# A change to a kernel

A Trainium2 kernel in raw Bass. Each change is traced through the code before it is run; then its result is given, and at the end why.

## The inputs

From the reference program:

~~~python
kernel_name = 'mk_gps_d2_gnn_r32_fb1e00'
~~~

The reference program's inputs, by name, type and shape:

~~~text
x: float32 [625, 512]
src: int32 [10000]
dst: int32 [10000]
L0_gnn_t0: float32 [1]
L0_gnn_mw1_0: float32 [512, 1024]
L0_gnn_mb1_0: float32 [1024]
L0_gnn_mlg_0: float32 [1024]
L0_gnn_mlb_0: float32 [1024]
L0_gnn_mw2_0: float32 [1024, 512]
L0_gnn_mb2_0: float32 [512]
L0_gnn_t1: float32 [1]
L0_gnn_mw1_1: float32 [512, 1024]
L0_gnn_mb1_1: float32 [1024]
L0_gnn_mlg_1: float32 [1024]
L0_gnn_mlb_1: float32 [1024]
L0_gnn_mw2_1: float32 [1024, 512]
L0_gnn_mb2_1: float32 [512]
L0_gnn_t2: float32 [1]
L0_gnn_mw1_2: float32 [512, 1024]
L0_gnn_mb1_2: float32 [1024]
L0_gnn_mlg_2: float32 [1024]
L0_gnn_mlb_2: float32 [1024]
L0_gnn_mw2_2: float32 [1024, 512]
L0_gnn_mb2_2: float32 [512]
L0_gnn_lng_1: float32 [512]
L0_gnn_lnb_1: float32 [512]
L0_gnn_lng_2: float32 [512]
L0_gnn_lnb_2: float32 [512]
L0_gnn_cw: float32 [1536, 512]
L0_gnn_cb: float32 [512]
L0_mix_qkv_w: float32 [512, 1536]
L0_mix_qkv_b: float32 [1536]
L0_mix_ln_g: float32 [512]
L0_mix_ln_b: float32 [512]
L0_mix_out_w: float32 [512, 512]
L0_mix_out_b: float32 [512]
L0_ffn_Wg: float32 [512, 8]
L0_ffn_W1: float32 [8, 512, 64]
L0_ffn_b1: float32 [8, 64]
L0_ffn_W2: float32 [8, 64, 512]
L0_ffn_b2: float32 [8, 512]
L1_gnn_W_e: float32 [8, 512, 64]
L1_gnn_W_r: float32 [8, 512, 64]
L1_gnn_a: float32 [8, 320]
L1_mix_W_qkv: float32 [1536, 512]
L1_mix_b_qkv: float32 [1536]
L1_mix_W_out: float32 [512, 512]
L1_mix_b_out: float32 [512]
L1_ffn_Wg: float32 [512, 8]
L1_ffn_bg: float32 [8]
L1_ffn_W1: float32 [8, 512, 64]
L1_ffn_b1: float32 [8, 64]
L1_ffn_W2: float32 [8, 64, 512]
L1_ffn_b2: float32 [8, 512]
L1_ffn_Ws1: float32 [512, 64]
L1_ffn_bs1: float32 [64]
L1_ffn_Ws2: float32 [64, 512]
L1_ffn_bs2: float32 [512]
~~~

## The kernel

This version passes the check below. Parts that the changes do not touch are left out, as marked.

~~~python
from contextlib import ExitStack
import concourse.bass as bass
from concourse import mybir
F32 = mybir.dt.float32
F16 = mybir.dt.float16
F32R = mybir.dt.float32r
I32 = mybir.dt.int32
U32 = mybir.dt.uint32
ALU = mybir.AluOpType
ACT = mybir.ActivationFunctionType
AX_X = mybir.AxisListType.X
RMAX = bass.bass_isa.ReduceOp.max
N, E, D = 625, 10000, 512
P = 125
NT = N // P
ET = E // P
KC = D // 128
HID = 2 * D
HC = HID // 128
# ... lines 20 to 26 stand in the diff
HEADROOM = 64.0
ARENA = 40500
HALF = 2 * ((N + 3) // 4)
PACK = 4096.0
CHUNKS = [(0, 3), (3, 6), (6, 10)]
LAG = 3
# ... lines 33 to 43 left out
COLS = [("mlg_0", HC), ("mlb_0", HC), ("mlg_1", HC), ("mlb_1", HC), ("mlg_2", HC), ("mlb_2", HC),
        ("ln_g", KC), ("ln_b", KC), ("q_b", KC), ("k_b", KC), ("a_prd", KC), ("a_difT", KC)]
# ... lines 46 to 53 left out
BESIDE_EDGES = ("kT", "qT", "v1", "kn", "ctx", "oT", "y1")
def psum_jobs():
    jobs = [(("xnT", 0, i), "act") for i in range(NT)]
    for i in range(NT):
        jobs += [(("qk", i), "dve"), (("v", i), "dve")]
    for l in range(LAYERS):
        for j in range(KC):
            jobs += [(("den", l, j), "dve"), (("num", l, j), "dve")]
        if l == 0:
            jobs += [(("kv",), "dve")]
            jobs += lagged(lambda i: [(("qfT", i), "act")], lambda i: [(("mo", i), "dve")],
                           lambda i: [(("moT", i), "act")], lambda i: [(("mw", i), "dve")])
        jobs += lagged(lambda i: [(("u", l, i), "dve")], lambda i: [(("gT", l, i), "act")],
                       lambda i: [(("y", l, i), "dve")])
        jobs += [(("yT", l, i), "act") for i in range(NT)]
        jobs += [(("cw", l, i), "dve") for i in range(NT)]
    jobs += [(("xnT", 1, i), "act") for i in range(NT)]
    jobs += [(("f0", i), "dve") for i in range(NT)]
    jobs += lagged(lambda i: [(("f0T", i), "act")], lambda i: [(("f0o", i), "dve")])
# ... lines 73 to 80 stand in the diff
    jobs += [(("oT", j), "act") for j in range(KC)]
    jobs += [(("y1", i), "dve") for i in range(NT)]
    for g in range(NT * H + LAG):
        if g < NT * H:
            jobs += [(("pair", g // H, g % H), "dve")]
        if g >= LAG:
            i, h = divmod(g - LAG, H)
            jobs += [(("exT", i, h), "act")]
            jobs += [(("att", i), "dve")] if h == H - 1 else []
    jobs += [(("xnT", 3, i), "act") for i in range(NT)]
    jobs += [(("f1", i), "dve") for i in range(NT)]
    jobs += lagged(lambda i: [(("f1T", i), "act")], lambda i: [(("f1o", i), "dve")])
    return jobs
# ... lines 94 to 100 left out
class PsumRing:
    SLOTS = 4
    def __init__(self, psum, filled, emptied):
        self.psum, self.filled_sem, self.emptied_sem = psum, filled, emptied
        self.place, self.nth, count = {}, [], {"act": 0, "dve": 0}
        self.at, self.before, last = [], [], {}
# ... lines 107 to 116 left out
    def claim(self, pe, name):
        before = self.before[self.place[name]]
        if before is not None:
            who, n = self.nth[before]
            pe.wait_ge(self.emptied_sem[who], n)
        return self.slot(name)
    def filled(self, last_matmul):
        last_matmul.then_inc(self.filled_sem, 1)
    def wait_filled(self, eng, name):
        eng.wait_ge(self.filled_sem, self.place[name] + 1)
        return self.slot(name)
    def emptied(self, last_read, name):
        last_read.then_inc(self.emptied_sem[self.nth[self.place[name]][0]], 1)
# ... lines 130 to 139 left out
    def wait(self, n=None):
        self.eng.wait_ge(self.sem, self.n if n is None else n)
def build_gps(nc, a, out):
    with ExitStack() as ctx:
        with nc.sbuf_tensor("arena", [128, ARENA], F32) as arena:
            pass
        rounded = {}
        for at, end, name in ((0, 13824, None), (13824, 18944, "ex_low"), (18944, 29184, None),
                              (29184, 34304, "high_0"), (34304, 39424, "high_1"),
                              (39424, ARENA, None)):
            rounded[name] = ctx.enter_context(
                nc.sbuf_tensor(name or f"beneath_{at}", [128, end - at], F32R))
# ... lines 152 to 154 left out
        def sig(name):
            if name not in signals:
                signals[name] = ctx.enter_context(nc.semaphore(name))
            return signals[name]
        ps = ctx.enter_context(nc.psum_tensor("ps", [128, 4096], F32))
        ring = PsumRing([ps[:, 1024 * s:1024 * (s + 1)] for s in range(4)], sig("psum_filled"),
                        {"act": sig("scalar_emptied"), "dve": sig("vector_emptied")})
        table = nc.dram_tensor("table", (N, TABLE), F32, kind="Internal").ap()
        pairs = nc.dram_tensor("pairs", (N * N, H), F32, kind="Internal").ap()
# ... lines 164 to 176 left out
        xnT = sb("xnT", [128, KC, N])
        def view(at, *shape, parts=128):
            n = 1
            for s in shape:
                n *= s
            v = arena[0:parts, at:at + n]
            if len(shape) == 2:
                v = v.rearrange("p (a b) -> p a b", a=shape[0])
            if len(shape) == 3:
                v = v.rearrange("p (a b c) -> p a b c", a=shape[0], b=shape[1])
            return v
# ... lines 188 to 193 left out
        def col(name, k, lo=0, hi=128):
            at = COL_AT[name][0] + k
            return cols[lo:hi, at:at + 1]
        def row(name, parts=P, lo=0, n=None):
            at, full = ROW_AT[name]
            n = n or full
            return a["rows"][at + lo:at + lo + n].partition_broadcast(parts)
# ... lines 201 to 212 left out
        xlT = view(23552, KC, N)
        ytmp = view(26052, D, parts=P)
        gT = view(26600, HC, N)
# ... lines 216 to 221 left out
        one_hot = view(20000, ONE_HOTS * N, parts=P).bitcast(F16) \
            .rearrange("p (k s n) -> p k s n", k=ONE_HOTS, s=2)
        iota16 = view(25000, 320, parts=P).bitcast(F16)[:, 0:N]
        fill = view(35540, N, parts=P)
        iotai = view(34304, N, parts=P)
        iota16z = view(35000, 256, parts=P).bitcast(F16)
        srcf = view(35300, ET, parts=P)
        dstf = view(35380, ET, parts=P)
        pairf = view(35460, ET, parts=P)
        dstm = view(36200, ET, parts=P)
        dstw = view(36280, ET, parts=P)
        above = view(36360, ET, parts=P)
# ... lines 234 to 256 left out
        fT = view(21504, 2, KC * P)
        wer = view(5000, KC, 2 * D)
        ar = view(9096, 4, D, parts=P)
        hr = view(11144, NT * TABLE, parts=P).rearrange("p (i c) -> p i c", i=NT)
        hea = view(13784, NT * H * (HD + 1) + WIDE - HD - 1, parts=P)
# ... lines 262 to 281 stand in the diff
        qT = view(0, KC, N)
        v1 = xn[:, :, :]
        wo1 = view(5000, KC, D)
        ctxb = view(2500, KC, 128)
        oT = view(27840, KC, N)
        v1r = view(3100, D, parts=P)
        b1or = view(3700, D, parts=P)
        DT = N * H
        pt = [view(18916 + DT * s, DT, parts=P) for s in range(2)]
        S = view(28916, H, N, parts=P)
        exTh = view(5700, H, N, parts=P)
        otmp = view(11200, D, parts=P)
        S_low = view(11800, 2, N, parts=P)
# ... lines 295 to 328 left out
        def _(sp):
            def load(dst, src, name):
                sp.dma_start(dst, src).then_inc(sig(name), 16)
            def w(name):
                return a[name].rearrange("(k p) n -> p k n", p=128)
            load(srci[:, :], a["src"].rearrange("(p t) -> p t", t=ET), "edges_loaded")
            load(dsti[:, :], a["dst"].rearrange("(p t) -> p t", t=ET), "edges_loaded")
# ... lines 336 to 341 left out
            sp.wait_ge(sig("fill_ready"), 1)
            for i in range(NT):
                load(pairs_by_src[i].rearrange("p (h d) -> p h d", h=H),
                     fill.unsqueeze(1).to_broadcast([P, H, N]), "pairs_filled")
            load(cw, w("cw")[:, 0:KC, :], "cw_loaded")
            ring.wait_emptied(sp, ("v", NT - 1))
# ... lines 348 to 350 left out
            ring.wait_emptied(sp, ("mw", NT - 1))
# ... lines 352 to 354 left out
            for l in range(1, LAYERS):
                ring.wait_emptied(sp, ("u", l - 1, NT - 1))
                load(w1, w(f"mw1_{l}"), "w1_loaded")
                load(b1r, row(f"mb1_{l}"), "b1_loaded")
                if l > 1:
                    sp.wait_ge(sig("xl_ready"), NT * (l - 1))
                load(lngr, row(f"lng_{l}"), "lng_loaded")
                load(lnbr, row(f"lnb_{l}"), "lng_loaded")
                ring.wait_emptied(sp, ("y", l - 1, NT - 1))
                load(w2, w(f"mw2_{l}"), "w2_loaded")
                load(b2r, row(f"mb2_{l}"), "b2_loaded")
                ring.wait_emptied(sp, ("cw", l - 1, NT - 1))
                load(cw, w("cw")[:, KC * l:KC * (l + 1), :], "cw_loaded")
            ring.wait_emptied(sp, ("u", LAYERS - 1, NT - 1))
            load(f0w1, w("f0_w1"), "f0_loaded")
            ring.wait_emptied(sp, ("num", LAYERS - 1, KC - 1))
            load(f0b1r, row("f0_b1"), "f0_loaded")
            ring.wait_emptied(sp, ("y", LAYERS - 1, NT - 1))
            load(f0w2, w("f0_w2"), "f0_loaded")
            load(f0b2, a["f0_b2"], "f0_loaded")
            ring.wait_emptied(sp, ("cw", LAYERS - 1, NT - 1))
            load(wer, w("w_er"), "gat_loaded")
            for n, name in enumerate(("a_abs", "a_src", "a_dst", "a_dif")):
                load(ar[:, n, :], row(name), "gat_loaded")
            ring.wait_emptied(sp, ("f0o", NT - 1))
            load(wqkv1, w("w_qkvT"), "mix1_loaded")
            load(v1r, row("v_b"), "mix1_loaded")
            load(b1or, row("b_out"), "mix1_loaded")
            for i in range(NT):
# ... lines 384 to 390 stand in the diff
                    ring.wait_emptied(sp, ("pair", i - 2, H - 1))
                load(pt[i % 2], pairs_by_src[i], f"pairs_loaded_{i % 2}")
                if i == 0:
                    load(f1w, w("f1_w"), "f1_loaded")
                    load(f1w2, w("f1_w2"), "f1_loaded")
                    load(f1w3, a["f1_w3"], "f1_loaded")
                    load(f1r, row("f1_b"), "f1_loaded")
            for i in range(NT):
                ring.wait_emptied(sp, ("f1o", i))
                load(out[P * i:P * (i + 1), :], x[:, i, :], "out_stored")
            sp.wait_ge(sig("out_stored"), 16 * NT)
        @block.gpsimd
        def _(pool):
            st = Steps(pool, sig("pool_step"))
            st.did(pool.iota(iotai, pattern=[[1, N]], base=0, channel_multiplier=0,
# ... lines 406 to 428 left out
            def leave_exm_low(l):
                for i in range(NT):
                    pool.wait_ge(sig("exm_high"), NT * l + i + 1)
                    pool.tensor_tensor(exm_low[:, i, :], exm[:, i, :],
                                       high[l][:, 1, i, :].bitcast(F32), ALU.subtract)\
# ... lines 434 to 436 left out
            for i in range(NT):
# ... lines 438 to 440 left out
                pool.tensor_scalar(ex[:, i, :], exm[:, i, :], tcol[0:P, 0:1], None, ALU.mult)\
                    .then_inc(sig("messages_ready"), 1)
            largest_exponent(0)
            for i in range(NT):
                pool.wait_ge(sig("ex_ready"), i + 1)
                pool.tensor_tensor(exm[:, i, :], exm[:, i, :], ex[:, i, :], ALU.mult)\
                    .then_inc(sig("exm_ready"), 1)
                pool.wait_ge(sig("exm_ready"), i + 1)
                pool.tensor_tensor(ex_low[:, i, :], ex[:, i, :], high[0][:, 0, i, :].bitcast(F32),
                                   ALU.subtract).then_inc(sig("ex_low_ready"), 1)
# ... lines 451 to 455 left out
            for i in range(NT):
# ... lines 457 to 459 left out
                st.did(pool.tensor_tensor(k3[:, i, :], k3[:, i, :], qk[:, i, D:], ALU.mult))
                st.wait()
                pool.tensor_tensor(k3[:, i, :], k3[:, i, :], qk[:, i, D:], ALU.mult)\
# ... lines 463 to 470 left out
            pool.iota(edge_iota32, pattern=[[1, N]], base=0, channel_multiplier=0,
# ... lines 472 to 474 left out
            def gather(k):
                pool.indirect_dma_start(
                    out=gs[:, k, :], out_offset=None, in_=table,
                    in_offset=bass.IndirectOffsetOnAxis(ap=ix[:, 3 * k:3 * k + 1], axis=0)
                ).then_inc(sig(f"gathered_{k}"), 16)
                pool.indirect_dma_start(
                    out=gd[:, k, :], out_offset=None, in_=table,
                    in_offset=bass.IndirectOffsetOnAxis(ap=ix[:, 3 * k + 1:3 * k + 2], axis=0)
                ).then_inc(sig(f"gathered_{k}"), 16)
            def scatter(k):
# ... lines 485 to 491 stand in the diff
            def gather_and_scatter(it, k):
                if k < GATHERS:
                    pool.wait_ge(sig("indices_ready"), it * GATHERS + k + 1)
# ... lines 495 to 502 stand in the diff
                gather_and_scatter(1, k)
            with pool.Fori(2, TURNS) as it:
                for k in range(TURN):
# ... lines 506 to 512 stand in the diff
                    pool.wait_ge(sig("larger_ready"), i * H + h + 1)
                    pool.tensor_tensor(S[:, h, :], S[:, h, :], counts[:, i, 0:N].bitcast(F32),
                                       ALU.mult).then_inc(sig("pair_weighted"), 1)
            rsqrt_ln(NT)
        @block.tensor
        def _(pe):
            mm = pe.matmul
            def turn(name, src_of, widths, at_of=None):
                slot = ring.claim(pe, name)
# ... lines 522 to 526 left out
                ring.filled(last)
            def product(slot, m, lhsT_of, rhs_of, ks, n, extra=None):
                for lo in range(0, n, 512):
                    hi = min(lo + 512, n)
                    for k in range(ks):
                        last = mm(slot[0:m, lo:hi], lhsT_of(k), rhs_of(k)[:, lo:hi],
                                  start=(k == 0), stop=(k == ks - 1))
                return last
            def nodes(t, i):
                return lambda k: t[:, k, P * i:P * (i + 1)]
            pe.wait_ge(sig("zeros_ready"), 1)
            for n, (lo, hi) in enumerate(CHUNKS):
# ... lines 539 to 543 left out
                with pe.Fori(lo, hi) as it:
# ... lines 545 to 553 left out
            def turn_xn(n):
                for i in range(NT):
                    pe.wait_ge(sig("xn_ready"), NT * n + i + 1)
                    turn(("xnT", n, i), lambda k: xn[:, i, 128 * k:128 * (k + 1)], [128] * KC,
# ... lines 558 to 561 left out
            for i in range(NT):
                ring.wait_emptied(pe, ("xnT", 0, i))
                slot = ring.claim(pe, ("qk", i))
                ring.filled(product(slot, P, nodes(xnT, i), lambda k: wqkv[:, k, :], KC, 2 * D))
                slot = ring.claim(pe, ("v", i))
                ring.filled(product(slot, P, nodes(xnT, i), lambda k: wqkv[:, k, 2 * D:], KC, D))
            def head_at(h):
                return 512 * (h // 4) + WIDE * (h % 4)
            def mix0():
                pe.wait_ge(sig("kf_ready"), NT)
                pe.wait_ge(sig("va_ones"), 2)
                slot = ring.claim(pe, ("kv",))
# ... lines 574 to 580 left out
                ring.filled(last)
# ... lines 582 to 585 left out
                def attend(i):
                    slot = ring.claim(pe, ("mo", i))
# ... lines 588 to 605 left out
            for l in range(LAYERS):
# ... lines 607 to 626 left out
                hT = xlT if l else xnT
                def widen(i):
                    slot = ring.claim(pe, ("u", l, i))
                    ring.filled(product(slot, P, nodes(hT, i), lambda k: w1[:, k, :], KC, HID))
# ... lines 631 to 634 left out
                def narrow(i):
                    slot = ring.claim(pe, ("y", l, i))
# ... lines 637 to 639 left out
                    ring.filled(product(slot, P, nodes(gT, i), lambda k: w2[:, k, :], HC, D))
# ... lines 641 to 649 left out
                for i in range(NT):
                    slot = ring.claim(pe, ("cw", l, i))
                    ring.wait_emptied(pe, ("yT", l, i))
                    ring.filled(product(slot, P, nodes(xlT, i), lambda k: cw[:, k, :], KC, D))
            turn_xn(1)
            pe.wait_ge(sig("f0_loaded"), 64)
            for i in range(NT):
                slot = ring.claim(pe, ("f0", i))
                ring.wait_emptied(pe, ("xnT", 1, i))
                ring.filled(product(slot, P, nodes(xnT, i), lambda k: f0w1[:, k, :], KC, WP))
# ... lines 660 to 663 left out
            def out_f0(i):
                slot = ring.claim(pe, ("f0o", i))
# ... lines 666 to 669 left out
                ring.filled(mm(slot[0:P, 0:D], twos[:, :], f0b2, start=False, stop=True))
# ... lines 671 to 673 left out
            for i in range(NT):
                slot = ring.claim(pe, ("hre", i))
                ring.wait_emptied(pe, ("xnT", 2, i))
                ring.filled(product(slot, P, nodes(xnT, i), lambda k: wer[:, k, :], KC, 2 * D))
# ... lines 678 to 682 left out
            def edge_turn(it):
                pe.wait_ge(sig("edge_hots_ready"), it + 1)
                for i in range(NT):
                    for s in range(2):
                        at = 512 * (i // 4) + P * (i % 4)
                        last = mm(turned[0:P, at:at + P], edge_hots[:, s, P * i:P * (i + 1)],
                                  edge_ident[:, s, :], start=(s == 0), stop=(s == 1))
                last.then_inc(sig("edge_turned"), 1)
                if not (isinstance(it, int) and it == 0):
                    pe.wait_ge(sig("scores_ready"), it * TURN)
# ... lines 693 to 699 left out
            def edge_turns(lo, hi):
                with pe.Fori(lo, hi) as it:
                    edge_turn(it)
            ring.wait_emptied(pe, ("hrT", NT - 1))
            pe.wait_ge(sig("table_ready"), NT)
# ... lines 705 to 726 stand in the diff
            for j in range(KC):
                for i in range(NT):
                    last = mm(slot[:, 128 * j:128 * (j + 1)], kn[:, i, 128 * j:128 * (j + 1)],
# ... lines 730 to 748 stand in the diff
                i, h = divmod(g, H)
                if i < NT:
                    slot = ring.claim(pe, ("pair", i, h))
                    ring.filled(product(slot, P, lambda k: hrTs[:, h, P * i:P * (i + 1)],
                                        lambda k: hrT[:, h // 2, :], 1, N))
# ... lines 754 to 759 left out
                if h == H - 1:
                    slot = ring.claim(pe, ("att", i))
# ... lines 762 to 769 left out
                    ring.filled(last)
            turn_xn(3)
            pe.wait_ge(sig("f1_loaded"), 64)
            for i in range(NT):
                slot = ring.claim(pe, ("f1", i))
                ring.wait_emptied(pe, ("xnT", 3, i))
                ring.filled(product(slot, P, nodes(xnT, i), lambda k: f1w[:, k, :], KC, WP))
# ... lines 777 to 781 left out
            def out_f1(i):
                slot = ring.claim(pe, ("f1o", i))
# ... lines 784 to 787 left out
                ring.filled(mm(slot[0:P, 0:D], g1T[0:KX, i % 2, 512:512 + P], f1w3,
# ... lines 789 to 791 left out
        def _(act):
            st = Steps(act, sig("scalar_step"))
            def copy(dst, src):
                return act.activation(dst, src, ACT.Copy)
            def empty_turned(name, dst, n, k=KC):
                slot = ring.wait_filled(act, name)
                ring.emptied(copy(dst, slot[0:128, 0:k * P].rearrange("p (k n) -> p k n", k=k)),
                             name)
            def xn_turned(n):
                for i in range(NT):
                    empty_turned(("xnT", n, i), xnT[:, :, P * i:P * (i + 1)], P)
            def exponentials(l):
                act.wait_ge(sig("zneg_ready"), l + 1)
                for i in range(NT):
                    act.activation(high[l][:, 0, i, :], ex[:, i, :], ACT.Exp,
                                   bias=zneg[0:P, :]).then_inc(sig("ex_high"), 1)
                    act.wait_ge(sig("ex_high"), NT * l + i + 1)
                    act.activation(ex[:, i, :], ex[:, i, :], ACT.Exp, bias=zneg[0:P, :])\
# ... lines 810 to 825 left out
            for i in range(NT):
                ring.wait_emptied(act, ("qk", i))
                act.activation(th[:, i, :], qk[:, i, :], ACT.Square).then_inc(sig("squares"), 1)
                act.activation(k3[:, i, :], qk[:, i, D:], ACT.Abs).then_inc(sig("k_abs"), 1)
# ... lines 830 to 839 left out
            def angles(f, s, name):
                for i in range(NT):
# ... lines 842 to 846 left out
                    act.activation(o[:, :, 0, :], t, ACT.Sin, scale=PI / 4, bias=PI / 2)\
# ... lines 848 to 860 left out
            for i in range(NT):
                act.activation(q2[:, i, :], q2[:, i, :], ACT.Ln, bias=1e-19)\
# ... lines 863 to 866 left out
            def q_turned(i):
# ... lines 868 to 874 left out
                ring.emptied(copy(o, v), ("qfT", i))
            def mo_turned(i):
# ... lines 877 to 879 left out
                for k in range(KC):
                    last = act.activation(moT[:, i % 2, P * k:P * (k + 1)],
                                          slot[:, P * k:P * (k + 1)], ACT.Identity,
                                          scale=col("ln_g", k), bias=col("ln_b", k))
                ring.emptied(last, ("moT", i))
            act.wait_ge(sig("cols_loaded"), 32)
            lagged(q_turned, lambda i: None, mo_turned)
            for l in range(LAYERS):
                for i in range(NT):
                    slot = ring.wait_filled(act, ("gT", l, i))
                    for k in range(HC):
                        at = four_to_bank(k)
                        last = act.activation(gT[:, k, P * i:P * (i + 1)], slot[:, at:at + P],
                                              ACT.Relu, scale=col(f"mlg_{l}", k),
                                              bias=col(f"mlb_{l}", k))
                    ring.emptied(last, ("gT", l, i))
# ... lines 896 to 906 left out
            for i in range(NT):
# ... lines 908 to 910 left out
                ring.emptied(copy(fT[:, i % 2, :], slot[:, 0:KC * P]), ("f0T", i))
# ... lines 912 to 914 left out
            def edge_turns(lo, hi):
                with act.Fori(lo, hi) as it:
                    act.wait_ge(sig("edge_turned"), it + 1)
                    act.activation(hotsT[:, 0:4, :], ring.psum[2][0:P, 0:4 * P]
                                   .rearrange("p (i n) -> p i n", i=4), ACT.Copy)\
                       .then_inc(sig("scalar_edge_step"), 1)
                    act.activation(hotsT[:, 4, :], ring.psum[2][0:P, 512:512 + P], ACT.Copy)\
# ... lines 922 to 941 stand in the diff
                    act.activation(ek[:, j, :], ek[:, j, :], ACT.Exp, bias=kmax[:, j:j + 1],
                                   accum_out=ksum[:, j:j + 1]).then_inc(sig("ek_ready"), 1)
            def k_natural():
                ring.wait_emptied(act, ("v1", NT - 1))
                for j in range(KC):
                    slot = ring.wait_filled(act, ("kn", j))
                    ring.emptied(copy(kn[:, :, 128 * j:128 * (j + 1)],
                                      slot[0:P, 0:NT * 128].rearrange("p (i c) -> p i c", i=NT)),
                                 ("kn", j))
            def out_turned():
# ... lines 952 to 968 stand in the diff
                    act.wait_ge(sig("bias_ready"), g + 1)
                    if g >= 2:
                        act.wait_ge(sig("larger_ready"), g - 1)
                    act.activation(S_low[:, g % 2, :], S[:, h, :], ACT.Exp, scale=0.2,
                                   bias=smax[:, 3 + h, 1:2]).then_inc(sig("exp_low"), 1)
                    act.wait_ge(sig("exp_low"), g + 1)
                    act.activation(S[:, h, :], S[:, h, :], ACT.Exp,
                                   bias=smax[:, 3 + h, 0:1]).then_inc(sig("pair_exp"), 1)
                if g >= LAG:
# ... lines 978 to 981 left out
                    ring.emptied(copy(exTh[:, h, :].rearrange("p (k n) -> p k n", k=NT),
# ... lines 983 to 987 left out
            for i in range(NT):
# ... lines 989 to 992 left out
                ring.emptied(copy(g1T[0:HD + H + 1, i % 2, 512:512 + P],
                                  slot[0:HD + H + 1, 512:512 + P]), ("f1T", i))
        @block.vector
        def _(v):
            st = Steps(v, sig("vector_step"))
            TT, TS, STT = v.tensor_tensor, v.tensor_scalar, v.scalar_tensor_tensor
# ... lines 999 to 1009 left out
            def ln_apply(dst, src):
# ... lines 1011 to 1013 left out
                return TS(dst, src, mv[:, i, 0:1], rstd[:, i:i + 1], ALU.subtract, ALU.mult)
# ... lines 1015 to 1028 left out
            st.did(STT(out=pairf, in0=srcf, scalar=float(N), in1=dstf, op0=ALU.mult, op1=ALU.add))
# ... lines 1030 to 1033 left out
            st.did(STT(out=dstm, in0=above, scalar=-float(HALF), in1=dstf, op0=ALU.mult,
                       op1=ALU.add))
            st.did(TS(dstw, above, PACK - 1, 1.0, ALU.mult, ALU.add))
            st.wait()
            def one_hots(k, t):
                TS(one_hot[:, k, 0, :], iota16, srcf[:, t], None, ALU.is_equal)\
                    .then_inc(sig("one_hots_ready"), 1)
                TS(one_hot[:, k, 1, 0:HALF], iota16[:, 0:HALF], dstm[:, t], dstw[:, t],
                   ALU.is_equal, ALU.mult)\
                    .then_inc(sig("one_hots_ready"), 1)
            for k in range(ONE_HOTS):
                one_hots(k, slice(k, k + 1))
            v.wait_ge(sig("x_loaded"), 16)
            ln_x()
            def one_hot_turns(lo, hi):
                with v.Fori(lo, hi) as it:
# ... lines 1050 to 1058 left out
            def largest_exponent(l):
# ... lines 1060 to 1062 left out
                TS(zneg, zall, -1.0, HEADROOM, ALU.mult, ALU.add).then_inc(sig("zneg_ready"), 1)
            def weigh(l, i):
                v.wait_ge(sig("ex_ready"), NT * l + i + 1)
                TT(exm[:, i, :], exm[:, i, :], ex[:, i, :], ALU.mult).then_inc(sig("exm_ready"), 1)
                v.wait_ge(sig("exm_ready"), NT * l + i + 1)
                TT(ex_low[:, i, :], ex[:, i, :], high[l][:, 0, i, :].bitcast(F32),
                   ALU.subtract).then_inc(sig("ex_low_ready"), 1)
# ... lines 1070 to 1125 left out
            TT(tn, nrm2, rn, ALU.mult).then_inc(sig("norms_ready"), 1)
            for s, name in ((1, "scaled_k"), (0, "scaled_q")):
                for i in range(NT):
                    TT(th[:, i, D * s:D * (s + 1)].rearrange("p (g e) -> p g e", e=HD),
                       qk[:, i, D * s:D * (s + 1)].rearrange("p (g e) -> p g e", e=HD),
                       rn[:, 16 * i + H * s:16 * i + H * (s + 1)].unsqueeze(2)
                       .to_broadcast([P, H, HD]), ALU.mult).then_inc(sig(name), 1)
            def aggregate(l, j):
# ... lines 1134 to 1147 left out
                TT(xT[:, j, :], xT[:, j, :], r[:, 0:N], ALU.add).then_inc(sig("hT_ready"), 1)
# ... lines 1149 to 1167 left out
            for i in range(NT):
                v.wait_ge(sig("q_logs"), i + 1)
                TT(q2[:, i, :].rearrange("p (h e) -> p h e", h=H),
                   q2[:, i, :].rearrange("p (h e) -> p h e", h=H),
                   pw[:, i, :].unsqueeze(2).to_broadcast([P, H, HD]),
                   ALU.mult).then_inc(sig("q_powers"), 1)
# ... lines 1174 to 1257 left out
            for i in range(NT):
                slot = ring.wait_filled(v, ("f0", i))
                st.did(v.tensor_copy(lg8[:, i, :], slot[0:P, 512:512 + H]))
                ring.emptied(v.tensor_copy(fh[:, i, :], slot[0:P, 0:D]), ("f0", i))
# ... lines 1262 to 1265 left out
            def two_weights(gap, exp):
                TT(p12[:, 1, :], top8[:, :, 1], top8[:, :, 0], ALU.subtract)\
# ... lines 1268 to 1273 left out
                st.did(TT(p12[:, 0, :], p12[:, 0, :], p12[:, 2, :], ALU.mult))
# ... lines 1275 to 1277 left out
            for i in range(NT):
                st.did(STT(out=fg1[:, i, :], in0=fh[:, i, :], scalar=p12[:, 2, i:i + 1],
                           in1=f0b1r, op0=ALU.mult, op1=ALU.add))
                STT(out=fg2[:, i, :], in0=fh[:, i, :], scalar=p12[:, 0, i:i + 1],
                    in1=f0b1r, op0=ALU.mult, op1=ALU.add).then_inc(sig("f0_in"), 1)
            for i in range(NT):
                v.wait_ge(sig("f0_gelu"), 2 * (i + 1))
                TT(fg1[:, i, :], fg1[:, i, :], fg2[:, i, :], ALU.add).then_inc(sig("fg_ready"), 1)
# ... lines 1286 to 1295 left out
            for i in range(NT):
# ... lines 1297 to 1299 left out
                ring.emptied(v.tensor_copy(hr[:, i, 0:D], slot[0:P, D:2 * D]), ("hre", i))
# ... lines 1301 to 1303 left out
                for n, t in ((2, he_i), (1, he_i),
                             (3, hr[:, i, 0:D].rearrange("p (h e) -> p h e", h=H))):
                    st.did(TT(tmp[:, n - 1, :].rearrange("p (h e) -> p h e", h=H), t,
                              ar[:, n, :].rearrange("p (h e) -> p h e", h=H), ALU.mult))
# ... lines 1308 to 1311 left out
                st.did(TT(tmp[:, 0, :], tmp[:, 0, :], tmp[:, 2, :], ALU.subtract))
# ... lines 1313 to 1317 left out
                st.did(TT(ends[:, i, :, 0], hr[:, i, D:D + H], hr[:, i, D + H:], ALU.add))
                st.wait()
                st.did(TS(ends[:, i, :, 1], ends[:, i, :, 0], 0.2, None, ALU.mult))
            ring.wait_emptied(v, ("hrT", NT - 1))
            st.wait()
            for h in range(H):
                half = slice(HD * (h % 2), HD * (h % 2 + 1))
                ins = TS(hrTs[half, h, :], hrT[half, h // 2, :],
                         col("a_prd", h // 2, HD * (h % 2), HD * (h % 2 + 1)),
                         col("a_difT", h // 2, HD * (h % 2), HD * (h % 2 + 1)), ALU.mult, ALU.add)
            ins.then_inc(sig("hrTs_ready"), 1)
            def k_largest(*js):
                for j in js:
# ... lines 1331 to 1338 stand in the diff
                st.did(v.memset(ctxb, 0.0))
                v.wait_ge(sig("ek_ready"), KC)
                st.did(v.reciprocal(krec, ksum))
                st.wait()
                slot = ring.wait_filled(v, ("ctx",))
                for j in range(KC):
                    for g in range(2):
                        r = slice(HD * g, HD * (g + 1))
                        last = TS(ctxb[r, j, HD * g:HD * (g + 1)],
# ... lines 1348 to 1355 stand in the diff
                    ring.emptied(TT(x[:, i, :], x[:, i, :], slot[0:P, 0:D], ALU.add), ("y1", i))
            def index(k, t):
                v.tensor_copy(ix[:, 3 * k:3 * k + 1], srci[:, t]).then_inc(sig("gat_step"), 1)
                v.tensor_copy(ix[:, 3 * k + 1:3 * k + 2], dsti[:, t])\
# ... lines 1360 to 1366 stand in the diff
            def edge_one_hots(it):
                if not (isinstance(it, int) and it == 0):
                    v.wait_ge(sig("edge_turned"), it)
                t = slice(GATHERS, TURN) if isinstance(it, int) and it == 0 \
                    else bass.ds(it * TURN + GATHERS, 1)
                TS(edge_hots[:, 0, :], edge_iota, edge_dstf[:, t], None, ALU.is_equal)\
                    .then_inc(sig("gat_step"), 1)
                TS(edge_hots[:, 1, :], edge_iota, edge_srcf[:, t], None, ALU.is_equal)\
# ... lines 1375 to 1386 stand in the diff
                v.wait_ge(sig("gat_sums"), number)
                if k < GATHERS:
                    v.wait_ge(sig("gat_ends"), ends_number)
                    e = e8[:, k, :]
                else:
                    e = ring.psum[3][0:P, 768:768 + H]
                TT(sc[:, k, :], sc[:, k, :], e, ALU.add).then_inc(sig("scores_ready"), 1)
            def edge_tile(it, k):
                static = isinstance(it, int)
                def one(at):
                    return slice(at, at + 1) if static else bass.ds(at, 1)
                def ready():
                    if k < GATHERS:
                        difference(k, (it + 1) * 32)
                        if not (static and it + 1 == TURNS):
                            index(k, one((it + 1) * TURN + k))
                    elif not (static and it + 1 == TURNS):
                        edge_one_hots(it + 1)
# ... lines 1405 to 1414 stand in the diff
            def edge_turns(lo, hi):
                with v.Fori(lo, hi) as it:
                    for k in range(TURN):
                        edge_tile(it, k)
            for k in range(GATHERS):
                index(k, slice(k, k + 1))
# ... lines 1421 to 1423 left out
            st.did(v.tensor_copy(edge_iota, edge_iota32))
            st.did(v.tensor_copy(edge_ident[:, 0, :], ident[0:P, 0:P]))
            st.did(TS(edge_ident[:, 1, :], ident[0:P, 0:P], -1.0, None, ALU.mult))
            st.wait()
            edge_one_hots(0)
# ... lines 1429 to 1447 stand in the diff
                    if h == 0:
                        v.wait_ge(sig(f"pairs_loaded_{i % 2}"), 16 * (i // 2 + 1))
                    p3 = pt[i % 2].rearrange("p (d h) -> p d h", h=H)
                    if i:
                        ring.wait_filled(v, ("exT", i - 1, h))
                    slot = ring.wait_filled(v, ("pair", i, h))
                    ring.emptied(v.tensor_tensor_reduce(
                        S[:, h, :], slot[0:P, 0:N], p3[:, :, h], 1.0, -3e38, ALU.add, ALU.max,
                        smax[:, 0, h:h + 1]), ("pair", i, h))
                    ring.wait_emptied(v, ("pair", i, h))
                    st.did(STT(out=smax[:, 2, h:h + 1], in0=smax[:, 0, h:h + 1], scalar=-1.0,
                               in1=ends[:, i, h, 0:1], op0=ALU.mult, op1=ALU.subtract))
                    st.wait()
                    st.did(STT(out=smax[:, 1, h:h + 1], in0=smax[:, 2, h:h + 1], scalar=0.2,
                               in1=smax[:, 2, h:h + 1], op0=ALU.mult, op1=ALU.min))
# ... lines 1463 to 1465 left out
                if 1 <= g <= NT * H:
                    v.wait_ge(sig("pair_exp"), g)
                    before = S[:, (g - 1) % H, :]
                    TT(before, before, S_low[:, (g - 1) % 2, :], ALU.max)\
                        .then_inc(sig("larger_ready"), 1)
                if g >= LAG and (g - LAG) % H == H - 1:
                    j = (g - LAG) // H
                    slot = ring.wait_filled(v, ("att", j))
                    ring.emptied(divide_heads(otmp, slot, 1e-16), ("att", j))
                    ring.wait_emptied(v, ("att", j))
                    st.did(TT(x[:, j, :], x[:, j, :], otmp, ALU.add))
# ... lines 1477 to 1479 left out
            for i in range(NT):
                slot = ring.wait_filled(v, ("f1", i))
                ring.emptied(TT(g1[:, i, 0:WX], slot[0:P, 0:WX], f1r, ALU.add), ("f1", i))
# ... lines 1483 to 1491 left out
            for i in range(NT):
                comb = g1[:, i, WX - H:WX]
                st.did(TS(comb, io8, idf8[:, i, 1:2], p12[:, 0, i:i + 1], ALU.is_equal, ALU.mult))
                st.did(TS(lg8[:, i, :], io8, idf8[:, i, 0:1], p12[:, 2, i:i + 1],
                          ALU.is_equal, ALU.mult))
                st.wait()
                st.did(TT(comb, comb, lg8[:, i, :], ALU.add))
                st.did(TS(g1[:, i, D:D + HD], g1[:, i, D:D + HD], 0.0, 0.5, ALU.max, ALU.mult))
# ... lines 1500 to 1502 left out
                STT(out=h3, in0=h3, scalar=0.0, in1=comb.unsqueeze(2).to_broadcast([P, H, HD]),
                    op0=ALU.max, op1=ALU.mult).then_inc(sig("g1_ready"), 1)
            for i in range(NT):
                add_to_x(("f1o", i), i)
def lay_out(i):
# ... lines 1508 to 1518 left out
    col = {f"{n}_{l}": i[f"L0_gnn_{n}_{l}"] for l in range(LAYERS) for n in ("mlg", "mlb")}
    col |= {"ln_g": i["L0_mix_ln_g"], "ln_b": i["L0_mix_ln_b"], "q_b": i["L1_mix_b_qkv"][:D],
            "k_b": i["L1_mix_b_qkv"][D:2 * D], "a_prd": heads[4], "a_difT": heads[2]}
# ... lines 1522 to 1525 left out
    out = {"x": i["x"], "src": i["src"], "dst": i["dst"],
           "rows": np.concatenate([vec[n] for n, _ in ROWS]),
           "cols": np.concatenate([col[n].reshape(-1, 128).T for n, _ in COLS], axis=1)}
# ... lines 1529 to 1554 left out
~~~

## The check

Each version is built for the chip and then run in the instruction-level simulator with its race detector on. The run must end, and the outputs must be finite and agree with the reference within bounds. A version can fail by a data race, a semaphore race, a deadlock, NaN or inf, wrong values, a read of memory that it has not written, or a refusal by the build. The simulator fills memory that was never written with NaN and refuses most reads of bytes that still belong to an earlier tile. The race detector takes semaphore waits and drains, with what follows from them, as order. Queue order serves between TensorE's matmuls and transposes, except in the row-tile case below; on another engine it does not order a compute instruction's write after an earlier compute instruction's read, whatever the distance. It also counts as data races, when nothing orders them, two engines on one PSUM bank and 32-partition quadrant, reads included; two matmuls from different row tiles of one tiling mode into one bank and quadrant; and two Pool instructions in which different Q7 cores both read or both write the same 16 partitions, the cores being counted from each operand's start partition. A wait on an engine's compute instruction covers its earlier compute instructions. Most reads of SBUF or PSUM bytes last written under another tensor's name are refused, padding included.

## Change 1, to the kernel above

~~~diff
--- before.py
+++ after.py
@@ -20,7 +20,7 @@
 H, HD = 8, 64
 LAYERS = 3
 ONE_HOTS = 8
-TURN = 4
+TURN = 5
 GATHERS = TURN - 1
 TURNS = ET // TURN
 TABLE = D + 2 * H
@@ -73,8 +73,7 @@
     jobs += [(("xnT", 2, i), "act") for i in range(NT)]
     jobs += [(("hre", i), "dve") for i in range(NT)]
     jobs += [(("hrT", i), "act") for i in range(NT)]
-    for j in range(KC):
-        jobs += [(("kT", j), "act"), (("qT", j), "act")]
+    jobs += [((name, j), "act") for name in ("kT", "qT") for j in range(KC)]
     jobs += [(("v1", i), "dve") for i in range(NT)]
     jobs += [(("kn", j), "act") for j in range(KC)]
     jobs += [(("ctx",), "dve")]
@@ -262,20 +261,20 @@
         hrT = view(16416, KC, N)
         hrTs = view(35500, H, N)
         gs = view(18916, GATHERS, TABLE, parts=P)
-        gd = view(20500, GATHERS, TABLE, parts=P)
-        edge_hots = view(22084, N + 1, parts=P).bitcast(F16)[:, 0:2 * N]\
+        gd = view(21028, GATHERS, TABLE, parts=P)
+        edge_hots = view(4220, N + 1, parts=P).bitcast(F16)[:, 0:2 * N]\
             .rearrange("p (s n) -> p s n", s=2)
-        edge_iota = view(22712, 320, parts=P).bitcast(F16)[:, 0:N]
+        edge_iota = view(34840, 320, parts=P).bitcast(F16)[:, 0:N]
         edge_ident = view(33900, 128, parts=P).bitcast(F16)[:, 0:2 * P]\
             .rearrange("p (s n) -> p s n", s=2)
         edge_srcf = view(34030, ET, parts=P)
         edge_dstf = view(34110, ET, parts=P)
         hotsT = view(34200, NT, P, parts=P)
-        edge_iota32 = view(34840, N, parts=P)
-        dif = view(23140, TURN, D, parts=P)
+        edge_iota32 = view(34200, N, parts=P)
+        difs = [view(23140 + D * k, D, parts=P) for k in range(GATHERS)] + [view(9608, D, parts=P)]
         tmp = view(23140, 3, D, parts=P)
-        sc = view(25188, TURN, H, parts=P)
-        ix = arena[0:P, 25220:25220 + 3 * TURN].bitcast(I32)
+        sc = view(10120, TURN, H, parts=P)
+        ix = arena[0:P, 10160:10160 + 3 * TURN].bitcast(I32)
         wqkv1 = view(25240, KC, 3 * D)
         ek = view(31384, KC, N)
         kn = view(25240, NT, D, parts=P)
@@ -384,7 +383,8 @@
                 sp.wait_ge(sig("table_ready"), i + 1)
                 load(table[P * i:P * (i + 1), :], hr[:, i, :], "table_stored")
             load(wo1, w("w_outT"), "wo1_loaded")
-            sp.wait_ge(sig("scattered"), 16 * ET)
+            for k in range(TURN):
+                sp.wait_ge(sig(f"scattered_{k}"), 16 * TURNS)
             ring.wait_emptied(sp, ("y1", NT - 1))
             for i in range(NT):
                 if i >= 2:
@@ -485,7 +485,7 @@
                 pool.indirect_dma_start(
                     out=pairs, out_offset=bass.IndirectOffsetOnAxis(
                         ap=ix[:, 3 * k + 2:3 * k + 3], axis=0),
-                    in_=sc[:, k, :], in_offset=None).then_inc(sig("scattered"), 16)
+                    in_=sc[:, k, :], in_offset=None).then_inc(sig(f"scattered_{k}"), 16)
             for k in range(GATHERS):
                 pool.wait_ge(sig("indices_ready"), k + 1)
                 gather(k)
@@ -495,8 +495,6 @@
                     pool.sem_inc(sig("gathers_begun"), 1)
                     gather(k)
                 pool.wait_ge(sig("scores_ready"), it * TURN + (k - TURN + 1))
-                if not (isinstance(it, int) and it == 1 and k == 0):
-                    pool.wait_ge(sig("scattered"), it * (16 * TURN) + 16 * (k - TURN))
                 pool.sem_inc(sig("scatters_begun"), 1)
                 scatter(k)
             for k in range(TURN):
@@ -506,7 +504,6 @@
                     gather_and_scatter(it, k)
             for k in range(TURN):
                 pool.wait_ge(sig("scores_ready"), ET - TURN + k + 1)
-                pool.wait_ge(sig("scattered"), 16 * (ET - TURN + k))
                 scatter(k)
             for i in range(NT):
                 for h in range(H):
@@ -705,22 +702,30 @@
             edge_turn(0)
             edge_turns(1, 2)
             pe.wait_ge(sig("mix1_loaded"), 48)
-            for js, turns in (((0, 1), (2, 4)), ((2, 3), (4, 6))):
-                for j in js:
-                    for name, lo in (("kT", D), ("qT", 0)):
-                        slot = ring.claim(pe, (name, j))
-                        ring.filled(product(
-                            slot, 128, lambda k: wqkv1[:, k, lo + 128 * j:lo + 128 * (j + 1)],
-                            lambda k: xnT[:, k, :], KC, N))
-                edge_turns(*turns)
-            for i in range(NT):
+            for n in range(2 * KC):
+                name, lo, j = (("kT", D), ("qT", 0))[n // KC] + (n % KC,)
+                slot = ring.claim(pe, (name, j))
+                ring.filled(product(
+                    slot, 128, lambda k: wqkv1[:, k, lo + 128 * j:lo + 128 * (j + 1)],
+                    lambda k: xnT[:, k, :], KC, N))
+                edge_turns(n + 2, n + 3)
+            def value(i):
                 slot = ring.claim(pe, ("v1", i))
                 ring.filled(product(slot, P, nodes(xnT, i), lambda k: wqkv1[:, k, 2 * D:], KC, D))
-            edge_turns(6, 8)
+            def mix1_project(i):
+                slot = ring.claim(pe, ("y1", i))
+                ring.filled(product(slot, P, nodes(oT, i), lambda k: wo1[:, k, :], KC, D))
+            value(0)
+            value(1)
+            edge_turns(10, 11)
+            value(2)
+            value(3)
+            edge_turns(11, 12)
+            value(4)
             for j in range(KC):
                 pe.wait_ge(sig("ek_ready"), j + 1)
                 turn(("kn", j), lambda k: ek[:, j, P * k:P * (k + 1)], [P] * NT, lambda k: 128 * k)
-            edge_turns(8, 10)
+            edge_turns(12, 13)
             slot = ring.claim(pe, ("ctx",))
             ring.wait_emptied(pe, ("kn", KC - 1))
             ring.wait_emptied(pe, ("v1", NT - 1))
@@ -730,19 +735,20 @@
                               v1[:, i, 128 * j:128 * (j + 1)], start=(i == 0),
                               stop=(i == NT - 1), skip_group_check=True)
             ring.filled(last)
-            edge_turns(10, 12)
+            edge_turns(13, 14)
             ring.wait_emptied(pe, ("ctx",))
             for j in range(KC):
                 slot = ring.claim(pe, ("oT", j))
                 ring.filled(product(slot, 128, lambda k: ctxb[:, j, :],
                                     lambda k: qT[:, j, :], 1, N))
-            edge_turns(12, 14)
+            edge_turns(14, 15)
             ring.wait_emptied(pe, ("oT", KC - 1))
             pe.wait_ge(sig("wo1_loaded"), 16)
-            for i in range(NT):
-                slot = ring.claim(pe, ("y1", i))
-                ring.filled(product(slot, P, nodes(oT, i), lambda k: wo1[:, k, :], KC, D))
-            edge_turns(14, TURNS)
+            mix1_project(0)
+            mix1_project(1)
+            edge_turns(15, 16)
+            for i in range(2, NT):
+                mix1_project(i)
             pe.wait_ge(sig("scores_ready"), ET)
             pe.wait_ge(sig("hrTs_ready"), 1)
             for g in range(NT * H + LAG):
@@ -922,20 +928,17 @@
                        .then_inc(sig("hotsT_ready"), 1)
                     for k in range(GATHERS):
                         act.wait_ge(sig("differences"), it * GATHERS + k + 1)
-                        act.activation(dif[:, k, :], dif[:, k, :], ACT.Abs)\
+                        act.activation(difs[k], difs[k], ACT.Abs)\
                            .then_inc(sig("abs_ready"), 1)
                     act.wait_ge(sig("edge_product"), it + 1)
-                    act.activation(dif[:, GATHERS, :].rearrange("p (b n) -> p b n", b=2),
+                    act.activation(difs[GATHERS].rearrange("p (b n) -> p b n", b=2),
                                    ring.psum[3][0:P, :].rearrange("p (b n) -> p b n", b=2)
                                    [:, :, 0:256], ACT.Abs).then_inc(sig("abs_ready"), 1)
-            def kq_turned(*js):
+            def kq_turned(name, dst, bias, *js):
                 for j in js:
-                    slot = ring.wait_filled(act, ("kT", j))
-                    ring.emptied(act.activation(ek[:, j, :], slot[:, 0:N], ACT.Identity,
-                                                bias=col("k_b", j)), ("kT", j))
-                    slot = ring.wait_filled(act, ("qT", j))
-                    ring.emptied(act.activation(qT[:, j, :], slot[:, 0:N], ACT.Identity,
-                                                bias=col("q_b", j)), ("qT", j))
+                    slot = ring.wait_filled(act, (name, j))
+                    ring.emptied(act.activation(dst[:, j, :], slot[:, 0:N], ACT.Identity,
+                                                bias=col(bias, j)), (name, j))
             def k_exponentials():
                 for j in range(KC):
                     act.wait_ge(sig("kmax_ready"), j + 1)
@@ -952,17 +955,20 @@
                 for j in range(KC):
                     slot = ring.wait_filled(act, ("oT", j))
                     ring.emptied(copy(oT[:, j, :], slot[:, 0:N]), ("oT", j))
-            edge_turns(0, 2)
-            kq_turned(0, 1)
-            edge_turns(2, 4)
-            kq_turned(2, 3)
-            edge_turns(4, 6)
+            edge_turns(0, 3)
+            kq_turned("kT", ek, "k_b", 0, 1)
+            edge_turns(3, 5)
+            kq_turned("kT", ek, "k_b", 2, 3)
+            edge_turns(5, 7)
+            kq_turned("qT", qT, "q_b", 0, 1)
             k_exponentials()
-            edge_turns(6, 8)
+            edge_turns(7, 9)
+            kq_turned("qT", qT, "q_b", 2, 3)
+            edge_turns(9, 12)
             k_natural()
-            edge_turns(8, 12)
+            edge_turns(12, 14)
             out_turned()
-            edge_turns(12, TURNS)
+            edge_turns(14, TURNS)
             for g in range(NT * H + LAG):
                 i, h = divmod(g, H)
                 if i < NT:
@@ -1331,8 +1337,8 @@
                     ring.wait_emptied(v, ("kT", j))
                     v.tensor_reduce(kmax[:, j:j + 1], ek[:, j, :], AX_X, ALU.max, negate=True)\
                         .then_inc(sig("kmax_ready"), 1)
-            def values():
-                for i in range(NT):
+            def values(*tiles):
+                for i in tiles:
                     slot = ring.wait_filled(v, ("v1", i))
                     ring.emptied(TT(v1[:, i, :], slot[0:P, 0:D], v1r, ALU.add), ("v1", i))
             def context():
@@ -1348,8 +1354,8 @@
                                   slot[r, 128 * j + HD * g:128 * j + HD * (g + 1)],
                                   krec[r, j:j + 1], None, ALU.mult)
                 ring.emptied(last, ("ctx",))
-            def mix1_out():
-                for i in range(NT):
+            def mix1_out(*tiles):
+                for i in tiles:
                     slot = ring.wait_filled(v, ("y1", i))
                     st.did(TT(x[:, i, :], x[:, i, :], b1or, ALU.add))
                     st.wait()
@@ -1360,7 +1366,7 @@
                     .then_inc(sig("indices_ready"), 1)
             def difference(k, landed):
                 v.wait_ge(sig(f"gathered_{k}"), landed)
-                TT(dif[:, k, :], gd[:, k, 0:D], gs[:, k, 0:D], ALU.subtract)\
+                TT(difs[k], gd[:, k, 0:D], gs[:, k, 0:D], ALU.subtract)\
                     .then_inc(sig("differences"), 1)
                 TT(e8[:, k, :], gd[:, k, D:D + H], gs[:, k, D:D + H], ALU.subtract)\
                     .then_inc(sig("gat_ends"), 1)
@@ -1375,12 +1381,12 @@
                     .then_inc(sig("edge_hots_ready"), 1)
             def score(k, t, number, ends_number, sent):
                 v.wait_ge(sig("abs_ready"), number)
-                TT(dif[:, k, :], dif[:, k, :], ar[:, 0, :], ALU.mult)\
+                TT(difs[k], difs[k], ar[:, 0, :], ALU.mult)\
                     .then_inc(sig("weighted"), 1)
                 v.wait_ge(sig("weighted"), number)
                 if sent is not None:
-                    v.wait_ge(sig("scattered"), sent)
-                v.tensor_reduce(sc[:, k, :], dif[:, k, :].rearrange("p (h e) -> p h e", h=H),
+                    v.wait_ge(sig(f"scattered_{k}"), sent)
+                v.tensor_reduce(sc[:, k, :], difs[k].rearrange("p (h e) -> p h e", h=H),
                                 AX_X, ALU.add).then_inc(sig("gat_sums"), 1)
                 v.tensor_copy(ix[:, 3 * k + 2:3 * k + 3], pairi[:, t])\
                     .then_inc(sig("gat_pairs"), 1)
@@ -1405,10 +1411,9 @@
                 if k:
                     ready()
                 if not (static and it == 0 and k == 0):
-                    sent = (it - 1) * (16 * TURN) + 16 * k
-                    slot = (k - 1) % TURN
+                    sent = it * 16 if k else (it - 1) * 16
                     done = it * GATHERS + k if k else None
-                    score(slot, one(it * TURN + (k - 1)), it * TURN + k, done,
+                    score((k - 1) % TURN, one(it * TURN + (k - 1)), it * TURN + k, done,
                           None if static and sent <= 0 else sent)
                 if not k:
                     ready()
@@ -1429,19 +1434,22 @@
             for it in range(2):
                 for k in range(TURN):
                     edge_tile(it, k)
-            k_largest(0, 1)
-            edge_turns(2, 4)
-            k_largest(2, 3)
-            edge_turns(4, 6)
-            values()
+            edge_turns(2, 6)
+            k_largest(0, 1, 2, 3)
             edge_turns(6, 10)
+            values(0, 1)
+            edge_turns(10, 11)
+            values(2, 3)
+            edge_turns(11, 12)
+            values(4)
+            edge_turns(12, 13)
             context()
-            edge_turns(10, 14)
-            mix1_out()
-            edge_turns(14, TURNS - 1)
+            edge_turns(13, 15)
+            mix1_out(0, 1)
             for k in range(TURN):
                 edge_tile(TURNS - 1, k)
-            score(GATHERS, slice(ET - 1, ET), ET, None, 16 * (ET - TURN))
+            score(GATHERS, slice(ET - 1, ET), ET, None, 16 * (TURNS - 1))
+            mix1_out(2, 3, 4)
             for g in range(NT * H + LAG):
                 i, h = divmod(g, H)
                 if i < NT:
~~~

### Trace

1. The hunks in order.
- `TURN` 4 to 5: `GATHERS` = 4, `TURNS` = 80 // 5 = 16.
- `psum_jobs`: kT 0..3, then qT 0..3.
- Arena moves: `gd` 21028, `edge_hots` 4220, `edge_iota` 34840, `edge_iota32` 34200, `difs` (four at 23140, one at 9608), `sc` 10120, `ix` 10160.
- SP waits on `scattered_k` for 16·16.
- Pool: one semaphore per scatter slot, and both waits on `scattered` are removed.
- PE, ACT and DVE: new interleaving of edge turns with mix1 jobs.
- `score` waits on `scattered_{k}`, with a new `sent`.

2. Space, in words.
- `TABLE` = 528. `gs` spans 18916..21028, `gd` 21028..23140, `difs[0..3]` 23140..25188, below `wqkv1` at 25240.
- `edge_hots` spans 4220..4846, above `b1or` (ends 4212) and below `wer`/`wo1` at 5000.
- `ar` has rows at 9096, 9608, 10120 and 10632. `difs[4]` takes row 1; `sc` (10120..10160) and `ix` (10160..10175) take row 2. `score` reads row 0 only.
- `edge_iota` spans 34840..35160. `edge_iota32` (34200..34825) now coincides with `hotsT`.
- `e8` is declared in omitted lines, so its size cannot be checked here.
- All moved views stay under the name `arena`.

3. Is `ix` written over `ar` row 2 before its reads end? The reads are `st.did(TT(tmp..., ar[:, n, :]...))`. After that loop stand `ring.wait_emptied(v, ("hrT", NT - 1))` and `st.wait()`, before `index(k, ...)`. That wait also covers `sc`. ACT's write of `difs[4]` follows `edge_product`, hence PE's wait on `edge_hots_ready`, which DVE raises later than that `st.wait()`. Ordered.

4. `hotsT` over `edge_iota32`. DVE reads it in `tensor_copy(edge_iota, edge_iota32)`, then `st.wait()`, then `edge_one_hots(0)`. ACT writes `hotsT` after `edge_turned` ≥ 1, which follows `edge_hots_ready` ≥ 1. The waits before Pool's iota (lines 463 to 470) are left out.

5. The scatter semaphores. In `gather_and_scatter(it, k)` scatter k sends tile (it−1)·5+k, after `scores_ready` ≥ 5it+k−4. For it=1, k=0 that is 1; for it=15, k=4 it is 75. The tail sends 75..79. Each slot gets 15+1 = 16 scatters, so 256, matching SP.
- k ≥ 1 in turn it scores slot k−1. Earlier scatters on that slot: turns 0..it−1, so `it * 16`. it=1, k=1 waits `scattered_0` ≥ 16.
- k=0 scores tile 5it−1 on slot 4, earlier scatters it−1: it=2 gives 16.
- The final score (tile 79, slot 4) waits for 16·15 = 240.
Can two scatters of one slot be in flight? The next one waits on `scores_ready` for a score that itself waited for the previous one to land. One per semaphore, so no ambiguous count.

6. What went with the removed waits? `pool.wait_ge(sig("scattered"), it * (16 * TURN) + 16 * (k - TURN))` asked, at it=1, k=1 with TURN 4, for 16: scatter 0 complete before scatter 1 issues. Every scatter thus followed the full completion of the one before. Now scatter of tile 1 waits only for `scores_ready` ≥ 2 and `indices_ready`. The score of tile 1 is `edge_tile(0, 2)`, static with `sent` = 0, so `None`: no wait on any scatter. Tiles 0..4 are scattered with no order among them. In a middle turn, tile 5it+1 waits on `scattered_1` for tile 5it−4, and through the previous score for 5it−5; tile 5it on slot 0 may still be in flight.

7. Do two unordered scatters touch the same bytes? Both write `out=pairs` at row `src·N + dst`, taken from `pairi[:, t]`. Edges are laid out `(p t)`, so tile t holds edges 80p+t. The kernel keeps `counts`, multiplied into `S`, which points to repeated pairs being expected. With 10000 edges drawn over 390625 pairs, about 10000²/2/390625 ≈ 128 repeats occur if the draw is uniform; the draw is not printed. Up to five tiles can be in flight, so tiles within distance 4 are unordered: about 310 of 3160 tile pairs, roughly 12 repeats. Each such repeat is two DMAs writing one 32-byte row of `pairs`. The Trainium skill, "DMA: Bandwidth & Descriptors", states that the same queue does not order two DMAs and only the completion semaphore does. The values are equal, since a score depends on src and dst only, but the check counts unordered writes, not values. No printed line orders these writes.

8. Deadlock through the ring? During `BESIDE_EDGES` the edge turns use `psum[2]` and `psum[3]`; the slot choice is omitted, and two slots are taken as the tight case.
- PE runs turns 0, 1, kT0, turn 2, kT1, turn 3, then kT2, which needs kT0 emptied. ACT empties it after its turns 0..2, which need PE turn 2: done.
- PE turn 3 needs `scores_ready` ≥ 15, scored in DVE turn 3, k=0, needing ACT turn 2 only.
- kT3 after turn 4; qT0 after turn 5 needs kT2 emptied, ACT does so after turn 4, kT3 issued before turn 5.
- qT2 after turn 7 needs qT0 emptied after ACT turn 6. PE turn 7 needs 35, DVE turn 7, k=0, after `k_largest`, which needs kT3 emptied: done.
- `k_exponentials` needs `kmax_ready` after DVE turn 5, needing ACT turn 5.
- value(0) after turn 9 needs qT2 emptied after ACT turn 8. DVE `values(0, 1)` precede its turn 10, and PE issued both before turn 10.
- value(2) needs v1 0, value(4) needs v1 2: both emptied in time.
- kn0 needs v1 3, kn1 needs v1 4 (after DVE turn 11, ACT turn 11). `k_natural` follows ACT turn 11.
- ctx after PE turn 12; `context()` after DVE turn 12; PE turn 13 needs 65 from DVE turn 13, after `context()`, with ctx already filled.
- oT after turn 13, ACT `out_turned` after turn 13. y1 0, 1 before turn 15; DVE empties them after turn 14.
- y1 2..4 against `mix1_out(2, 3, 4)`, after the final score, which needs ACT turn 15 and PE turn 15, issued before y1 2.
No cycle forms.

9. `pt[0]` at 18916 overlays `gs`; SP loads it after all scatters, which follow every score. `S`, `exTh` and `oT` keep their places.

10. Weighing. Layout, counts and interleaving close on printed lines. The one open fault is step 7: consecutive scatters into `pairs` lose their only ordering. If the detector takes the whole of `pairs` as the footprint, tiles 0 and 1 collide on every schedule; if it tracks rows, repeated pairs in nearby tiles still collide with high likelihood. A pass would need no such repeat. The forecast is a data race on `pairs`.

Verdict before the run: it fails with a data race (chance of passing: 27 in 100).

### Result

The version failed with a data race.

~~~text
RaceCondition: Single-core race (core 0)
WRITE(pairs) without proper synchronization with prior op WRITE(pairs) that updates scattered_0 to 16, but this WRITE only waited on scattered_0 >= 0. Both are SDMA packets (numbered per (queue, engine) ring, over the whole run, in the order their producers registered them): prior is packet #10 on SWDGE queue 0 (qPoolDynamic) engine 3; current is packet #19 on SWDGE queue 0 (qPoolDynamic) engine 1: different SDMA engines of one queue, and nothing but a waited semaphore orders packets across engines. Remedy: wait the earlier DMA's semaphore before issuing the later one, or keep every packet of  [cut]
Prior Instruction I-398 :  PL DMACopy out=[dt.float32@pairs_set:[[8, 390625], [1, 8]]] in=[dt.float32@arena_set+10120:[[40500, 125], [1, 8]], dt.int32@arena_set+10162:[[40500, 125], [1, 1]], R[Pool_last_index_396]] queue=qPoolDynamic mode=Copy oob_is_err=True cce_op=AluOpType.bypass single_packet=False ant_dge_precooked=False  update:S[scattered_0]+=16
Current Instruction I-437 :  PL DMACopy out=[dt.float32@pairs_set:[[8, 390625], [1, 8]]] in=[dt.float32@arena_set+10144:[[40500, 125], [1, 8]], dt.int32@arena_set+10171:[[40500, 125], [1, 1]], R[Pool_last_index_435]] queue=qPoolDynamic mode=Copy oob_is_err=True cce_op=AluOpType.bypass single_packet=False ant_dge_precooked=False  update:S[scattered_3]+=16
~~~

## Trying a fix

Steps 6 and 7 found it. I-398 reads `sc` at 10120 (slot 0, tile 0); I-437 reads 10144 and raises `scattered_3` (slot 3, tile 3), having waited on `scattered_0` >= 0. The message is cut. Each scatter needs the preceding slot's full count, tail included.

~~~diff
--- before.py
+++ after.py
@@ -496,4 +496,7 @@
                     gather(k)
                 pool.wait_ge(sig("scores_ready"), it * TURN + (k - TURN + 1))
+                if not (isinstance(it, int) and it == 1 and k == 0):
+                    pool.wait_ge(sig(f"scattered_{(k - 1) % TURN}"),
+                                 it * 16 if k else (it - 1) * 16)
                 pool.sem_inc(sig("scatters_begun"), 1)
                 scatter(k)
@@ -505,4 +508,6 @@
             for k in range(TURN):
                 pool.wait_ge(sig("scores_ready"), ET - TURN + k + 1)
+                pool.wait_ge(sig(f"scattered_{(k - 1) % TURN}"),
+                             16 * (TURNS if k else TURNS - 1))
                 scatter(k)
             for i in range(NT):
~~~

Every scatter now follows the completion of the one before, so all writes to `pairs` form one chain. For k >= 1 the preceding slot has `it` scatters; for k = 0 slot 4 has `it - 1`. In the tail the counts are 240, then 256. Each wait names a DMA already issued, so no cycle arises. The remaining risk is a fault hidden behind this one, such as the moved views against left-out ones, `e8` among them. Chance of passing: 83 in 100.

The patched version passed the check.

The pass confirms that the two Pool waits close the reported race and that the new counts let the run end; the patched version was not run on a chip. The patch cures the fault and gives up the overlap of scatters, keeping one semaphore per slot. "all writes to `pairs` form one chain" is too wide: SP also fills `pairs_by_src`, likely a view of `pairs`; the chain holds the scatters. The moved views passed only together.

## Why change 1 failed

The deciding rule is in the message and in the Trainium skill, "DMA: Bandwidth & Descriptors": sharing a queue does not order the writes of two DMAs; a waited completion semaphore does. Before the change, `pool.wait_ge(sig("scattered"), it * (16 * TURN) + 16 * (k - TURN))` and its tail form protected these writes. The shared bytes are likely a row repeated in both tiles. Harm on a chip is unsettled (not run): both writers likely carry equal scores.

The trace in hindsight. Steps 6 and 7 decided it, and they hold: the removed Pool waits were the only order between scatters of tiles fewer than `TURN` apart; the waits in `score` order only those farther apart.

The reported pair is tiles 0 and 3, not 0 and 1, which likely favours step 10's second branch, tracking by row. Step 7's repeat count assumed a uniform draw, and "The values are equal" rests on unprinted lines, notably slot 4's PSUM path. Steps 2 (`e8`), 3 (`edge_product`), 4 (the iota waits) and 8 (two slots) leaned on left-out lines. The patched version keeps that layout and interleaving and passed, which closes those doubts in the simulator only. The trace named no second fault, and the run of the patched version showed none.

To carry over. When one DMA semaphore is split into one per slot and the issuer's waits are dropped, check the destination as well as the source slot: indirect scatters into one DRAM tensor whose rows can repeat need a completion wait or an explicit drain on Pool between them.
